# A change to a kernel

A Trainium2 kernel in Tile. Each change is traced through the code before it is run; then its result is given, and at the end why.

## The inputs

From the reference program:

~~~python
kernel_name = 'mk_conv_seq_d1_conv_nchw512_3e84c6'
def setup_inputs(seed: int = 0):
    np.random.seed(seed)
    _w = jnp.asarray
    def _rec_inputs():
        import jax
        import jax.numpy as jnp
        _gk = jax.random.key(seed)
        x = -0.0001732 + 1 * jax.random.normal(jax.random.fold_in(_gk, 1), (4, 512, 48, 48), jnp.float32)
        return x
    x = _rec_inputs()
    def _L0_conv_setup():
        import math
        import jax, jax.numpy as jnp
        import numpy as np
        EPS = 1e-05
        NUM_GROUPS = 32
        def _group_norm(x, scale, bias):
            b, c, h, w = x.shape
            xr = x.reshape(b, NUM_GROUPS, c // NUM_GROUPS, h, w)
            mean = xr.mean(axis=(2, 3, 4), keepdims=True)
            var = xr.var(axis=(2, 3, 4), keepdims=True)
            xn = ((xr - mean) * jax.lax.rsqrt(var + EPS)).reshape(b, c, h, w)
            return xn * scale[None, :, None, None] + bias[None, :, None, None]
        key = jax.random.key(seed)
        ks = jax.random.split(key, 4)
        B, C, H, W = (4, 512, 48, 48)
        return {'x': jax.random.normal(ks[0], (B, C, H, W), dtype=jnp.float32), 'gn_scale': jnp.ones((C,), dtype=jnp.float32), 'gn_bias': jnp.zeros((C,), dtype=jnp.float32), 'qkv_w': jax.random.normal(ks[1], (3 * C, C), dtype=jnp.float32) * (1.0 / math.sqrt(C)), 'qkv_b': jnp.zeros((3 * C,), dtype=jnp.float32), 'proj_w': jax.random.normal(ks[2], (C, C), dtype=jnp.float32) * (1.0 / math.sqrt(C)), 'proj_b': jnp.zeros((C,), dtype=jnp.float32), 'num_heads': 8}
    _L0_conv_all = _L0_conv_setup()
    _L0_conv_in = {k: v for k, v in _L0_conv_all.items() if k in ('gn_scale', 'gn_bias', 'qkv_w', 'qkv_b', 'proj_w', 'proj_b', )}
    del _L0_conv_all
    return {
        "x": x,
        "L0_conv_gn_scale": _L0_conv_in["gn_scale"],
        "L0_conv_gn_bias": _L0_conv_in["gn_bias"],
        "L0_conv_qkv_w": _L0_conv_in["qkv_w"],
        "L0_conv_qkv_b": _L0_conv_in["qkv_b"],
        "L0_conv_proj_w": _L0_conv_in["proj_w"],
        "L0_conv_proj_b": _L0_conv_in["proj_b"],
    }
~~~

## The kernel

This version passes the check below. Parts that the changes do not touch are left out, as marked.

~~~python
import math
from collections import deque
from contextlib import ExitStack
import numpy as np
import concourse.bass as bass
import concourse.tile as tile
from concourse import mybir
from concourse._compat import with_exitstack
from concourse.masks import make_identity
F32 = mybir.dt.float32
F32R = mybir.dt.float32r
F16 = mybir.dt.float16
I32 = mybir.dt.int32
AF = mybir.ActivationFunctionType
ALU = mybir.AluOpType
AX = mybir.AxisListType
PSUM = bass.MemoryType.PSUM
DRAM = bass.MemoryType.DRAM
B, C, T = 4, 512, 48 * 48
HEADS, D = 8, 64
GROUP = C // 32
EPS = 1e-5
P = 128
NC = C // P
NPAIR = HEADS // 2
NG = B * NPAIR
NT = T // P
SCALE = float(np.float16(1.0 / math.sqrt(math.sqrt(D))))
BURST = 3
BEHIND = 2
LAG = 2
GTB = 384
GNB = T // GTB
GTPB = GTB // P
QB = 512
QBLOCKS = [(o, min(QB, T - o)) for o in range(0, T, QB)]
NQ = len(QBLOCKS)
SUM_MIN, SUM_MAX = 256.0, 60000.0
IDLE = {"sync": 62, "scalar": 27, "gpsimd": 64, "tensor": 190}
# ... lines 40 to 51 left out
):
    nc = tc.nc
    const = ctx.enter_context(tc.tile_pool(name="const", bufs=1))
    xpool = ctx.enter_context(tc.tile_pool(name="xpool", bufs=2))
    blkp = ctx.enter_context(tc.tile_pool(name="blkp", bufs=2))
    apool = ctx.enter_context(tc.tile_pool(name="apool", bufs=5))
    ppool = ctx.enter_context(tc.tile_pool(name="ppool", bufs=4))
    work = ctx.enter_context(tc.tile_pool(name="work", bufs=2))
    ps_s = ctx.enter_context(tc.tile_pool(name="ps_s", bufs=2, space=PSUM))
    ps_av = ctx.enter_context(tc.tile_pool(name="ps_av", bufs=1, space=PSUM))
    ps_m = ctx.enter_context(tc.tile_pool(name="ps_m", bufs=2, space=PSUM))
    ps_w = ctx.enter_context(tc.tile_pool(name="ps_w", bufs=1, space=PSUM))
    def load_x(b):
        chunks = []
        for c in range(NC):
            t = xpool.tile([P, T], F32, tag=f"x{c}", name=f"x_{b}_{c}")
            for h in range(2):
                cols = bass.ts(h, T // 2)
                nc.sync.dma_start(t[:, cols], x[b, bass.ts(c, P), cols])
            chunks.append(t)
        return chunks
    xs = {0: load_x(0)}
    gsc = const.tile([P, NC], F32, name="gsc")
    gbi = const.tile([P, NC], F32, name="gbi")
    bqkv = const.tile([P, 3 * NC], F32, name="bqkv")
    bproj = const.tile([P, NC], F32, name="bproj")
    wqkv = const.tile([P, NC, 3 * C], F32, name="wqkv")
    wproj = const.tile([P, NC, C], F32, name="wproj")
# ... lines 80 to 83 left out
    for part in (1, 0, 2):
# ... lines 85 to 89 left out
    ident = const.tile([P, P], F16, name="ident")
    make_identity(nc, ident)
    gmat = const.tile([P, P // GROUP, GROUP], F32, name="gmat")
# ... lines 93 to 104 left out
    mhalf = const.tile([P, NC], F32, name="mhalf")
    nc.gpsimd.memset(mhalf, -0.5)
    bqk = const.tile([P, 2 * NC], F32, name="bqk")
    nc.vector.tensor_scalar(bqk, bqkv[:, : 2 * NC], SCALE, None, ALU.mult)
    kq = []
    for s in range(2):
        ke = const.tile([P, T], F16, name=f"ke{s}")
        ko = const.tile([P, T], F16, name=f"ko{s}")
        qe = const.tile([P, T], F16, name=f"qe{s}")
        qo = const.tile([P, T], F16, name=f"qo{s}")
        vv = const.tile([P, NT, 2, D + 1], F16, name=f"vv{s}")
# ... lines 116 to 121 left out
    sums = []
    for s in range(2):
        t = const.tile([P, GTB], F32, name=f"sums{s}")
# ... lines 125 to 127 left out
    def norm_items(b):
        mv = work.tile([P, NC, 2], F32, tag="mv", name=f"mv_{b}")
        items = []
        def chunk(c):
            st = work.tile([P, GNB, 6], F32, tag="st", name=f"st_{b}_{c}")
            for j in range(GNB):
                nc.vector.bn_stats(st[:, j, :], xs[b][c][:, bass.ts(j, GTB)])
            nc.vector.bn_aggr(mv[:, c, :], st.rearrange("p j s -> p (j s)"))
        def finish():
            pm = ps_w.tile([P, NC], F32, tag="pw", name=f"gmean_{b}")
            nc.tensor.matmul(pm, gmat2, mv[:, :, 0], start=True, stop=True)
            mean = work.tile([P, NC], F32, tag="gmean", name=f"mean_{b}")
            nc.vector.tensor_copy(mean, pm)
            dev = work.tile([P, NC], F32, tag="gdev", name=f"dev_{b}")
            nc.vector.tensor_tensor(dev, mv[:, :, 0], mean, ALU.subtract)
            dev2 = work.tile([P, NC], F32, tag="gdev2", name=f"dev2_{b}")
            nc.vector.tensor_tensor(dev2, dev, dev, ALU.mult)
            var = work.tile([P, NC], F32, tag="gvar", name=f"var_{b}")
            nc.vector.tensor_tensor(var, mv[:, :, 1], dev2, ALU.add)
            pv = ps_w.tile([P, NC], F32, tag="pw", name=f"gvar_{b}")
            nc.tensor.matmul(pv, gmat2, var, start=True, stop=True)
            veps = work.tile([P, NC], F32, tag="veps", name=f"veps_{b}")
            nc.vector.tensor_scalar(veps, pv, EPS, None, ALU.add)
            rstd = work.tile([P, NC], F32, tag="rstd", name=f"rstd_{b}")
            nc.gpsimd.tensor_tensor(rstd, veps, mhalf, ALU.pow)
            ga = work.tile([P, NC], F32, tag="ga", name=f"ga_{b}")
            nc.vector.tensor_tensor(ga, rstd, gsc, ALU.mult)
            mga = work.tile([P, NC], F32, tag="mga", name=f"mga_{b}")
            nc.vector.tensor_tensor(mga, mean, ga, ALU.mult)
            gb = work.tile([P, NC], F32, tag="gb", name=f"gb_{b}")
# ... lines 158 to 163 left out
    def pair_items(g):
        b, pr = divmod(g, NPAIR)
        ke, ko, qe, qo, vv = kq[g % 2]
        hn, pw = {}, {}
        items = []
        def load_hn(key, j):
            t = blkp.tile([P, NC, GTB], F32, tag="blk", name=f"hn_{g}_{key}")
# ... lines 171 to 181 left out
        def mm(part, key, c, name):
            if c == 0:
                pw[name] = ps_w.tile([P, GTB], F32, tag="pw", name=f"{name}_{g}")
            o = part * C + pr * P
            nc.tensor.matmul(
                pw[name],
                wqkv[:, c, o : o + P],
                hn[key][:, c, :],
                start=(c == 0),
                stop=(c == NC - 1),
            )
        def project(part, key, name, done):
            for c in range(NC):
                def one(c=c):
                    mm(part, key, c, name)
                    if c == NC - 1:
                        done(pw[name])
                items.append((0.64, one))
        def put_qk(part, j, even, odd):
            def done(ps):
                col = part * NPAIR + pr
                for lo, t in ((0, even), (D, odd)):
                    nc.scalar.activation(
                        t[lo : lo + D, bass.ts(j, GTB)],
                        ps[lo : lo + D, :],
                        AF.Identity,
                        bias=bqk[lo : lo + D, col : col + 1],
                        scale=SCALE,
                    )
            return done
        def put_v(j):
            def done(ps):
                vt = work.tile([P, GTB], F16, tag="vt", name=f"vt_{g}_{j}")
                col = 2 * NPAIR + pr
                nc.scalar.activation(vt, ps, AF.Identity, bias=bqkv[:, col : col + 1])
                pt = ps_w.tile([P, GTPB, 2, D], F16, tag="pw", name=f"vtr_{g}_{j}")
                for i in range(GTPB):
                    nc.tensor.transpose(
                        pt[:, i, :, :].rearrange("p h d -> p (h d)"),
                        vt[:, bass.ts(i, P)],
                        ident,
                    )
                nc.vector.tensor_copy(vv[:, bass.ts(j, GTPB), :, 0:D], pt)
            return done
        def max_tile(j, i, s, mx):
            t0 = (j * GTPB + i) * P
            for h, (q, k) in enumerate(((qe, ke), (qo, ko))):
                lo = h * D
                pm = ps_m.tile([P, GTB], F32, tag="pm", name=f"pm_{g}_{j}_{i}_{s}_{h}")
# ... lines 231 to 238 left out
        def put_max(j, mx):
            nm = work.tile([P, 2, GTPB], F32, tag="nm", name=f"nm_{g}_{j}")
            nc.vector.tensor_reduce(nm, mx, AX.X, ALU.max, negate=True)
            hl = work.tile([P, 2, GTPB, 2], F16, tag="hl", name=f"hl_{g}_{j}")
            nc.vector.tensor_copy(hl[:, :, :, 0], nm)
            nc.vector.tensor_tensor(hl[:, :, :, 1], nm, hl[:, :, :, 0], ALU.subtract)
            pt = ps_w.tile([P, GTB], F32, tag="pw", name=f"mt_{g}_{j}")
# ... lines 246 to 258 left out
        for j in range(GNB):
# ... lines 260 to 263 left out
            def new_mx(j=j, mx=mx):
                mx[0] = work.tile([P, 2, GTPB, GNB], F32, tag="mx", name=f"mx_{g}_{j}")
            items.append((0.0, new_mx))
            for i in range(GTPB):
                for s in range(GNB):
                    items.append(
                        (0.35, lambda j=j, i=i, s=s, mx=mx: max_tile(j, i, s, mx[0]))
                    )
            items.append((0.3, lambda j=j, mx=mx: put_max(j, mx[0])))
            items.append(("block", j))
        return items
    atts = {}
    def proj_items(b, j):
        cols = bass.ts(j, GTB)
        at, pw = {}, {}
        def load():
            at[0] = blkp.tile([P, NC, GTB], F32, tag="blk", name=f"a32_{b}_{j}")
            for c in range(NC):
                nc.gpsimd.tensor_copy(at[0][:, c, :], atts[b * NPAIR + c][:, cols])
        def one(o, c):
            if c == 0:
                pw[o] = ps_w.tile([P, GTB], F32, tag="pw", name=f"pr_{b}_{j}_{o}")
            nc.tensor.matmul(
                pw[o],
                wproj[:, c, bass.ts(o, P)],
                at[0][:, c, :],
                start=(c == 0),
                stop=(c == NC - 1),
            )
            if c == NC - 1:
                xt = xs[b][o][:, cols]
                nc.vector.scalar_tensor_tensor(
                    xt, pw[o], bproj[:, o : o + 1], xt, ALU.add, ALU.add
                )
                nc.sync.dma_start(out[b, bass.ts(o, P), cols], xt)
        items = [(0.0, load)]
        for o in range(NC):
            for c in range(NC):
                items.append((0.64, lambda o=o, c=c: one(o, c)))
        return items
    def attend(g, items):
        ke, ko, qe, qo, vv = kq[g % 2]
        heads = ((ke, qe, D + 2), (ko, qo, P))
        att = apool.tile([P, T], F16, tag="att", name=f"att_{g}")
        atts[g] = att
        steps = [(j, h, s) for j in range(GNB) for h in range(2) for s in range(NT // 2)]
        total = sum(w for w, _ in items) or 1.0
        done, nxt = 0.0, 0
        pt, av, avs = {}, {}, {}
        def scores(k):
            j, h, s = steps[k]
            kk, qq, rows = heads[h]
            ps = ps_s.tile([P, 2, 512], F32, tag="ps", name=f"ps_{g}_{k}")
            for i in range(2):
                nc.tensor.matmul(
                    ps[:, i, :GTB],
                    kk[0:rows, bass.ts(2 * s + i, P)],
                    qq[0:rows, bass.ts(j, GTB)],
                    start=True,
                    stop=True,
                )
            pt[k] = ppool.tile([P, 2, GTB], F16, tag="p", name=f"p_{g}_{k}")
            nc.scalar.activation(pt[k], ps[:, :, :GTB], AF.Exp)
        def values(k):
            j, h, s = steps[k]
            if s == 0:
                av[0] = ps_av.tile([D + 1, GTB], F32, tag="av", name=f"av_{g}_{j}_{h}")
            for i in range(2):
                nc.tensor.matmul(
                    av[0],
                    vv[:, 2 * s + i, h, :],
                    pt[k][:, i, :],
                    start=(s == 0 and i == 0),
                    stop=(s == NT // 2 - 1 and i == 1),
                )
            del pt[k]
            if s < NT // 2 - 1:
                return
            if h == 0:
                avs[j] = work.tile([P, GTB], F32, tag="avs", bufs=3, name=f"avs_{g}_{j}")
# ... lines 344 to 349 left out
            inv = work.tile([P, GTB], F32, tag="inv", name=f"inv_{g}_{j}")
            nc.vector.reciprocal(inv[0:97, :], sm[0:97, :])
            for jj in (j - 1, j):
                r = 64 * (jj % 2)
                ib = work.tile([P, GTB], F32, tag="ib", name=f"ib_{g}_{jj}")
# ... lines 355 to 358 left out
                )
        n = len(steps)
        for k in range(n + LAG):
            if k < n:
                scores(k)
            share = total * (k + 1) / (n - 4)
            while nxt < len(items) and done <= share:
                w, run = items[nxt]
                run()
                done += w
                nxt += 1
            if k >= LAG:
                values(k - LAG)
        while nxt < len(items):
            items[nxt][1]()
            nxt += 1
    def merged(items, at_block):
        found = []
        for it in items:
            if it[0] == "block":
                found += at_block(it[1])
            else:
                found.append(it)
        return found
    nothing = lambda j: []
    for _, run in norm_items(0) + merged(pair_items(0), nothing):
        run()
    last = B * NPAIR - 1
    for g in range(last + 1):
        b, pr = divmod(g, NPAIR)
        items = []
        if pr == 1 and b + 1 < B:
            xs[b + 1] = load_x(b + 1)
        if pr == 2 and b + 1 < B:
            items += norm_items(b + 1)
        if g < last:
            at_block = nothing
            if pr == 0 and b > 0:
# ... lines 397 to 415 left out
):
    nc = tc.nc
    RES = NC
    const = ctx.enter_context(tc.tile_pool(name="const", bufs=1))
    xpool = ctx.enter_context(tc.tile_pool(name="xpool", bufs=1))
    qkp = ctx.enter_context(tc.tile_pool(name="qkp", bufs=3))
    vpool = ctx.enter_context(tc.tile_pool(name="vpool", bufs=1))
    apool = ctx.enter_context(tc.tile_pool(name="apool", bufs=2 * NPAIR - 1))
    ppool = ctx.enter_context(tc.tile_pool(name="ppool", bufs=3))
    work = ctx.enter_context(tc.tile_pool(name="work", bufs=2))
    small = ctx.enter_context(tc.tile_pool(name="small", bufs=2))
    dram = ctx.enter_context(tc.tile_pool(name="dram", bufs=4, space=DRAM))
    ps_s = ctx.enter_context(tc.tile_pool(name="ps_s", bufs=3, space=PSUM))
    ps_av = ctx.enter_context(tc.tile_pool(name="ps_av", bufs=1, space=PSUM))
    ps_w = ctx.enter_context(tc.tile_pool(name="ps_w", bufs=1, space=PSUM))
    hn = {}
    SPARE = {(1, 2): lambda c: ("res", RES), (1, 3): lambda c: (f"a32_{c}", 1)}
    def load_x(b, j, c, engine):
        o, n = QBLOCKS[j]
        name = f"x_{b}_{c}_{j}"
        if (b, j) in SPARE:
            tag, bufs = SPARE[b, j](c)
            t = work.tile([P, n], F32, tag=tag, bufs=bufs, name=name)
        else:
            t = xpool.tile([P, n], F32, tag=f"x{c}_{j}", name=name)
        engine.dma_start(t, x[b, bass.ts(c, P), o : o + n])
        hn[b, c, j] = t
    def load_block(b, j):
        for c in range(NC):
            load_x(b, j, c, nc.sync)
    gsc = const.tile([P, NC], F32, name="gsc")
    gbi = const.tile([P, NC], F32, name="gbi")
    bqkv = const.tile([P, 3 * NC], F32, name="bqkv")
    bproj = const.tile([P, NC], F32, name="bproj")
    wqkv = const.tile([P, NC, 3 * C], F32, name="wqkv")
# ... lines 451 to 453 left out
    nc.gpsimd.dma_start(bproj, proj_b)
    def load_w(part, cols, engine):
        cols = slice(part * C + cols.start, part * C + cols.stop)
        engine.dma_start(
            wqkv[:, :, cols], qkv_wT[:, cols].rearrange("(c p) o -> p c o", p=P)
        )
    for c in range(NC):
        for j in range(NQ):
            load_x(0, j, c, nc.scalar if c == 0 and j % 2 else nc.sync)
        if c == 0:
            load_w(1, slice(0, P), nc.scalar)
            load_w(0, slice(0, P), nc.scalar)
    load_w(1, slice(P, C), nc.sync)
    load_w(0, slice(P, C), nc.sync)
    load_w(2, slice(0, C), nc.sync)
    bv = const.tile([P, C], F32, name="bv")
    brow = dram.tile([1, C], F32, tag="brow", bufs=1, name="brow")
    nc.sync.dma_start(
        brow.rearrange("a (n p) -> a n p", p=P),
        qkv_b[:, 2 * NC :].rearrange("p n -> n p").unsqueeze(0),
    )
    nc.sync.dma_start(bv, brow.to_broadcast((P, C)))
    whi = const.tile([P, NC, C], F32R, name="whi")
    wlo = const.tile([P, NC, C], F32R, name="wlo")
    wproj = {}
    def load_wproj(c):
        wproj[c] = work.tile([P, C], F32, tag="res", bufs=RES, name=f"wproj_{c}")
        nc.sync.dma_start(wproj[c], proj_wT[bass.ts(c, P), :])
    def split_wproj(c):
        w = wproj.pop(c)
        nc.vector.tensor_copy(whi[:, c, :], w)
        nc.vector.tensor_tensor(
            wlo[:, c, :], w, whi[:, c, :].bitcast(F32), ALU.subtract
        )
    mhalf = const.tile([P, 2], F32, name="mhalf")
    nc.gpsimd.memset(mhalf, -0.5)
    ones = const.tile([P, 1], F32, name="ones")
    nc.gpsimd.memset(ones, 1.0)
    ones16 = const.tile([P, D], F16, name="ones16")
    nc.gpsimd.memset(ones16, 1.0)
    share = const.tile([P, P // GROUP, GROUP], F32, name="share")
# ... lines 495 to 505 left out
    fine = const.tile([P, 2 * QB // P], F32, name="fine")
    nc.gpsimd.memset(fine, 1.0)
    alone = [True]
    def chain_bank(name):
        if alone[0]:
            return ps_s.tile([P, 2, QB], F32, tag="ps", name=name)[:, 0, :]
        return ps_w.tile([P, QB], F32, tag="pw", name=name)
    def small_bank(name):
        return ps_w.tile([P, QB], F32, tag="pw", name=name)
    stat, coef, ab = {}, {}, {}
    ALL = range(NC)
    SQ = 32
    NGROUP = SQ // GROUP
    moments = const.tile([P, 3, SQ], F32, name="moments")
    nc.gpsimd.memset(moments, 1.0)
    def stats(b, j, c):
        if b not in stat:
            stat[b] = small.tile([P, NC, NQ, 6], F32, tag="st", bufs=1, name=f"st_{b}")
        nc.vector.bn_stats(stat[b][:, c, j, :], hn[b, c, j])
    def aggregate(b, chunks=ALL):
        for c in chunks:
            nc.vector.bn_aggr(
                moments[:, 1:, c], stat[b][:, c].rearrange("p j s -> p (j s)")
            )
    def small_tile(n, tag):
        return small.tile([P, n], F32, tag=tag, bufs=1, name=tag)
    def group_scale(b, chunks=ALL):
# ... lines 533 to 539 left out
        veps = small_tile(NGROUP, "veps")
        nc.vector.tensor_scalar(veps, grouped[:, :, 1], EPS, None, ALU.add)
        rstd = small_tile(NGROUP, "rstd")
        nc.gpsimd.tensor_tensor(rstd, veps, mhalf, ALU.pow)
        both = small_tile(SQ * 2, "both").rearrange("p (s c) -> p s c", s=2)
        spread = both.rearrange("p s (g j) -> p s g j", g=NGROUP)
        nc.vector.tensor_copy(
            spread[:, 0], grouped[:, :, 0:1].to_broadcast((P, NGROUP, GROUP))
        )
        coef[b, chunks[0]] = both, spread, rstd
    def coefficients(b, chunks=ALL):
        both, spread, rstd = coef.pop((b, chunks[0]))
        nc.vector.tensor_copy(
            spread[:, 1], rstd.unsqueeze(2).to_broadcast((P, NGROUP, GROUP))
        )
        cols = small_tile(SQ * 2, "cols").rearrange("p (s c) -> p s c", s=2)
        nc.vector.transpose(cols, both)
        cs = slice(chunks[0], chunks[-1] + 1)
        ga, mga, gb = (
            small.tile([P, NC], F32, tag=f"{n}{chunks[0] % 2}", name=f"{n}_{b}")[:, cs]
# ... lines 560 to 566 left out
    def scale_bias(c, tag, col, mg):
        ga, gb = (small_tile(1, f"{n}_{tag}") for n in ("ga", "gb"))
        nc.vector.tensor_tensor(ga, col, gsc[:, c : c + 1], ALU.mult)
        nc.vector.tensor_scalar(gb, col, mg, gbi[:, c : c + 1], ALU.mult, ALU.add)
        ab[0, c] = ga, gb
    def shifted(c, tag, mean):
        mg = small_tile(1, f"mg_{tag}")
        nc.vector.scalar_tensor_tensor(
            mg, mean, -1.0, gsc[:, c : c + 1], ALU.mult, ALU.mult
        )
        return mg
    def by_scalar(t, scale, bias):
        nc.scalar.activation(t, t, AF.Identity, bias=bias, scale=scale)
    def by_vector(t, scale, bias):
        nc.vector.tensor_scalar(t, t, scale, bias, ALU.mult, ALU.add)
    def first_group(meanwhile):
        c = 0
# ... lines 584 to 586 left out
        pv = ps_s.tile([P, 2, QB], F32, tag="ps", name="first_vars")[:, 0, 0:1]
        dev, dev2, veps, rstd = (
            small_tile(1, f"first_{n}") for n in ("dev", "dev2", "veps", "rstd")
        )
        nc.tensor.matmul(pm, by, mean, start=True, stop=True)
        nc.tensor.matmul(pv, by, var, start=True, stop=False)
        nc.vector.tensor_tensor(dev, mean, pm, ALU.subtract)
        nc.vector.tensor_tensor(dev2, dev, dev, ALU.mult)
        nc.tensor.matmul(pv, by, dev2, start=False, stop=True)
        mg = shifted(c, "a", pm)
        small_first, then = hn[0, c, NQ - 1], hn[0, c, 0]
        by_scalar(small_first, gsc[:, c : c + 1], mg)
        by_scalar(then, gsc[:, c : c + 1], mg)
        nc.vector.tensor_scalar(veps, pv, EPS, None, ALU.add)
        nc.gpsimd.tensor_tensor(rstd, veps, mhalf[:, 0:1], ALU.pow)
        meanwhile()
# ... lines 603 to 605 left out
        for j in range(1, NQ - 1):
            by_scalar(hn[0, c, j], *ab[0, c])
    def next_group(c):
        tag = "ab"[c % 2]
        def by_group(t):
            return t.rearrange("p (g j) -> p g j", g=NGROUP)
        def to_channels(t):
            return t.unsqueeze(2).to_broadcast((P, NGROUP, GROUP))
        aggregate(0, (c,))
        turned = small_tile(SQ * 3, "turned")
# ... lines 616 to 619 left out
        veps, rstd = small_tile(NGROUP, "veps"), small_tile(NGROUP, "rstd")
        nc.vector.tensor_scalar(veps, grouped[:, :, 1], EPS, None, ALU.add)
        nc.gpsimd.tensor_tensor(rstd, veps, mhalf, ALU.pow)
        means, mean_cols = small_tile(SQ, "means"), small_tile(SQ, "mean_cols")
        nc.vector.tensor_copy(by_group(means), to_channels(grouped[:, :, 0]))
        nc.vector.transpose(mean_cols, means)
        mg = shifted(c, tag, mean_cols[:, c : c + 1])
        first = hn[0, c, NQ - 1]
        by_scalar(first, gsc[:, c : c + 1], mg)
        scales, cols = small_tile(SQ, "scales"), small_tile(SQ, "cols")
        nc.vector.tensor_copy(by_group(scales), to_channels(rstd))
        nc.vector.transpose(cols, scales)
        by_scalar(first, cols[:, c : c + 1], gbi[:, c : c + 1])
        scale_bias(c, tag, cols[:, c : c + 1], mg)
        for j in range(NQ - 1):
            by_scalar(hn[0, c, j], *ab[0, c])
    def norm(b, j, c):
        t = hn[b, c, j]
        ga, gb = ab[b, c]
        nc.vector.tensor_scalar(t, t, ga, gb, ALU.mult, ALU.add)
    def piece(us, run, first=False, last=False, when=None):
        return [us, run, first, last, when, 0, NG]
    def chain_pieces(us, one, steps):
        def run(chunks):
            for c in chunks:
                one(c)
        return [
            piece(us * len(chunks), lambda chunks=chunks: run(chunks), i == 0, last)
            for i, chunks in enumerate(steps)
            for last in (i == len(steps) - 1,)
        ]
    idle_left = dict(IDLE)
    def idle_once(*engines):
        for engine in engines:
            if idle_left[engine] > 0:
                idle_left[engine] -= 1
                getattr(nc, engine).nop("place", nofuse=True)
    HALVES = (range(NC // 2), range(NC // 2, NC))
    WHOLE = (range(NC),)
    qk = {}
    def qk_steps(g, part, j, bank=None):
# ... lines 661 to 663 left out
        def one(c):
            if g not in qk:
                qk[g] = [
                    qkp.tile([P, T], F16, tag=a, name=f"{a}_{g}") for a in ("q", "k")
                ]
            if c == 0 and bank is None:
                pw[0] = chain_bank(f"pqk_{g}_{part}_{j}")
            w0 = part * C + pr * P
            for lo in (0, D):
                nc.tensor.matmul(
                    pw[0][lo : lo + D, :n],
                    wqkv[:, c, w0 + lo : w0 + lo + D],
                    hn[b, c, j],
                    start=(c == 0),
                    stop=(c == NC - 1),
                )
                idle_once("tensor")
            def evacuate():
                col = part * NPAIR + pr
                nc.vector.tensor_scalar(
                    qk[g][part][:, o : o + n],
                    pw[0][:, :n],
                    bqkv[:, col : col + 1],
                    SCALE,
                    ALU.add,
                    ALU.mult,
                )
            if bank is not None:
                return evacuate
            if c == NC - 1:
                evacuate()
        return one
    def qk_chain(g, part, j):
        n = QBLOCKS[j][1]
        steps = qk_steps(g, part, j)
        return chain_pieces(n / 600.0, steps, HALVES if n == QB else WHOLE)
    vv = {}
    def v_chain(b, half, i):
        cols = bass.ts(half, C // 2)
        pw = {}
        def one(a):
            if a == 0:
                if i == 0:
                    vv[b, half] = vpool.tile(
                        [P, NT, C // 2], F16, tag=f"v{half}", name=f"v{half}_{b}"
                    )
                pw[0] = chain_bank(f"pv_{b}_{half}_{i}").rearrange(
                    "p (a n) -> p a n", a=2
                )
            at = (i + a) * P % QB
            for c in range(NC):
                for lo in (0, D):
                    nc.tensor.matmul(
                        pw[0][lo : lo + D, a, :],
                        hn[b, c, i * P // QB][:, at + lo : at + lo + D],
                        wqkv[:, c, 2 * C + half * C // 2 :][:, : C // 2],
                        start=(c == 0),
                        stop=(c == NC - 1),
                    )
            if a == 1:
                nc.vector.tensor_tensor(
                    vv[b, half][:, i : i + 2, :],
                    pw[0],
                    bv[:, cols].unsqueeze(1).to_broadcast((P, 2, C // 2)),
                    ALU.add,
                )
        return chain_pieces(1.72, one, (range(1), range(1, 2)))
# ... lines 731 to 740 left out
    def rows_of(dram_tensor, b, j, chunks):
        o, n = QBLOCKS[j]
        found = dram_tensor[b, chunks[0] * P : (chunks[-1] + 1) * P, o : o + n]
        return found.rearrange("(m p) n -> p m n", p=P)
    def residual(b, j, chunks):
        n = QBLOCKS[j][1]
        if in_two(b, j):
            tag = f"x{chunks[0]}_{(j - NQ + 2) % 3}"
            xt = xpool.tile([P, QB], F32, tag=tag, name=f"r_{b}_{j}_{chunks[0]}")
        else:
            xt = work.tile(
                [P, QB], F32, tag="res", bufs=RES, name=f"r_{b}_{j}_{chunks[0]}"
            )
        xt = xt.rearrange("p (m n) -> p m n", n=n)
        nc.sync.dma_start(xt, rows_of(x, b, j, chunks))
        res[b, j, chunks[0]] = xt
    def in_two(b, j):
        return b == B - 1 and j >= NQ - 3
    def left_over(b, j):
        return b == B - 1 and j >= NQ - 2
    divided = [-1]
    def beside_exps():
        return range(NC - 1 if divided[0] == now[0] else NC // 2, NC)
    EARLY = range(2)
    def att32(b, j, pairs=range(NC), beside=None):
        o, n = QBLOCKS[j]
        for c in pairs:
            if left_over(b, j):
                t = xpool.tile([P, n], F32R, tag=f"x{c}_{j}", name=f"a32_{b}_{j}_{c}")
            elif in_two(b, j) and c in EARLY:
                t = xpool.tile(
                    [P, n], F32R, tag=f"x{2 * c + 1}_1", name=f"a32_{b}_{j}_{c}"
                )
            else:
                t = work.tile(
# ... lines 776 to 781 left out
            else:
                nc.scalar.copy(at32[b, j, c], source)
    def proj_chain(b, j, m, ps, pairs=range(NC)):
        n = QBLOCKS[j][1]
        steps = [(c, w) for c in pairs for w in (whi, wlo)]
        for i, (c, w) in enumerate(steps):
            nc.tensor.matmul(
                ps[:, :n],
                w[:, c, bass.ts(m, P)],
                at32[b, j, c],
                start=(i == 0),
                stop=(i == len(steps) - 1),
            )
    FIRST, LAST = range(NC - 1), range(NC - 1, NC)
    def proj_run(b, j, chunks, pairs=range(NC), bank=None):
        n = QBLOCKS[j][1]
        if bank is None:
            bank = chain_bank(f"pr_{b}_{j}_{chunks[0]}")
        places = [bank[:, i * n : (i + 1) * n] for i in range(len(chunks))]
        for m, ps in zip(chunks, places):
            proj_chain(b, j, m, ps, pairs)
        xt = res[b, j, chunks[0]]
        def evacuate():
            if pairs == LAST:
                ps = bank[:, : len(chunks) * n].rearrange("p (m n) -> p m n", n=n)
                nc.vector.tensor_tensor(xt, ps, xt, ALU.add)
            else:
                for i, m in enumerate(chunks):
                    bias = bproj[:, m : m + 1]
                    nc.vector.scalar_tensor_tensor(
                        xt[:, i], places[i], bias, xt[:, i], ALU.add, ALU.add
                    )
        def store(engine=nc.sync):
            engine.dma_start(rows_of(out, b, j, chunks), xt)
        return evacuate, store
    def proj_piece(b, j, chunks, pairs=range(NC), ahead=None):
        def run():
            evacuate, store = proj_run(b, j, chunks, pairs)
            evacuate()
            if pairs == LAST:
                finished.add((j, chunks[0]))
            if pairs != FIRST:
                loads.append((now[0] + 1, store))
            if ahead is not None:
                loads.append((now[0] + 1, ahead))
        return piece(QB / 290.0 * len(pairs) / NC, run, True, True)
    def proj_pieces(b, j):
        def ahead(k):
            if k < len(proj_list) and not in_two(b, proj_list[k][0]):
                residual(b, *proj_list[k])
        def begin():
            if in_two(b, j):
                att32(b, j, LAST)
            elif (b, j) == (B - 1, 0):
                att32(b, j, range(len(EARLY), NC))
            else:
                att32(b, j)
            if j == 0:
                ahead(0)
                ahead(1)
# ... lines 842 to 848 left out
    nothing = const.tile([1, 1], I32, name="nothing")
    nc.gpsimd.memset(nothing, 0)
    def expect_end(*engines):
        taken = nc.values_load(
            nothing[0:1, 0:1],
            engines=engines,
            min_val=0,
            max_val=1,
            skip_runtime_bounds_check_because="it is a constant",
        )
        tc.mark_branch_hint_location("fallback", taken, engines)
    open_sums = set()
    av, acc, pts, avx, sums, rowd, ibs = {}, {}, {}, {}, {}, {}, {}
    stream = []
    for g in range(NG):
        for j, (o, n) in enumerate(QBLOCKS):
            count = NT * n // QB // BURST
            stream += [(g, j, k, k == count - 1) for k in range(count)]
    per_pair = len(stream) // NG
    per_batch = per_pair * NPAIR
    def scores(u, ahead_of_last=None):
        g, j, k, _ = u
        o, n = QBLOCKS[j]
        per = QB // n
        qt, kt = qk[g]
        pt = ppool.tile([P, BURST, 2, QB], F16, tag="p", name=f"p_{g}_{j}_{k}")
        for r in range(BURST):
            if r == BURST - 1 and ahead_of_last:
                ahead_of_last()
            ps = ps_s.tile([P, 2, QB], F32, tag="ps", name=f"ps_{g}_{j}_{k}_{r}")
            for a in range(per):
                i = (k * BURST + r) * per + a
                for h in range(2):
                    rows = slice(h * D, (h + 1) * D)
                    nc.tensor.matmul(
                        ps[:, h, a * n : (a + 1) * n],
                        kt[rows, bass.ts(i, P)],
                        qt[rows, o : o + n],
                        start=True,
                        stop=True,
                    )
            nc.scalar.activation(pt[:, r], ps, AF.Exp)
        pts[u] = pt
    def values(u):
        g, j, k, last = u
        b, pr = divmod(g, NPAIR)
        o, n = QBLOCKS[j]
        per = QB // n
        pt = pts.pop(u)
        if k == 0:
            if j == 0:
                atts[g] = apool.tile([P, T], F16, tag="att", name=f"att_{g}")
            av[0] = ps_av.tile([P, QB], F32, tag="av", name=f"av_{g}_{j}")
        for r in range(BURST):
            for a in range(per):
                i = (k * BURST + r) * per + a
                for h in range(2):
                    lo = h * D
                    nc.tensor.matmul(
                        av[0][lo : lo + D, :n],
                        vv[b, pr // 2][:, i, pr % 2 * P + lo : pr % 2 * P + lo + D],
                        pt[:, r, h, a * n : (a + 1) * n],
                        start=(i == 0),
                        stop=(i == NT - 1),
                    )
        if last and u is not stream[-1]:
            avx[g, j] = work.tile([P, QB], F32, tag="avx", name=f"avx_{g}_{j}")
            nc.vector.tensor_copy(avx[g, j][:, :n], av[0][:, :n])
    joins = deque()
    def add(u):
        g, j, k, last = u
        pt = pts[u]
        if k == 0:
            acc[g, j] = [pt]
            return
        if j >= NQ - 2 and g == NG - 1 and (last or j == NQ - 1):
            acc[g, j].append(pt)
            return
        before = acc[g, j][0]
        if k == 1:
            acc[g, j] = [
                work.tile(
                    [P, BURST, 2, QB], F16, tag="acc", bufs=1, name=f"acc_{g}_{j}"
                )
            ]
        t = acc[g, j][0]
        nc.vector.tensor_tensor(t, before, pt, ALU.add)
        if last:
            acc[g, j] = [t[:, :1]]
            def join(r):
                nc.vector.tensor_tensor(t[:, 0], t[:, 0], t[:, r], ALU.add)
            for r in range(1, BURST - 1):
                join(r)
            joins.append(lambda: join(BURST - 1))
    def add_up(g, j, bank=None, more=False):
        o, n = QBLOCKS[j]
        per = QB // n
        sl = bank
        if bank is None:
            sl = ps_av.tile([P, QB], F32, tag="av", name=f"sl_{g}_{j}")
# ... lines 949 to 954 left out
        for i, (t, r, a) in enumerate(steps):
            for h in range(2):
                lo = h * D
                nc.tensor.matmul(
                    sl[lo : lo + D, :n],
                    ones16,
                    t[:, r, h, a * n : (a + 1) * n],
                    start=(i == 0 and (g, j) not in open_sums),
                    stop=(i == len(steps) - 1 and not more),
                )
        if more:
            acc[g, j] = []
            open_sums.add((g, j))
        return sl
    def rows(g, j, sl):
        o, n = QBLOCKS[j]
        sx = work.tile([P, QB], F32, tag="rows", name=f"slx_{g}_{j}")
        nc.vector.tensor_copy(sx[:, :n], sl[:, :n])
        sm = small.tile([P, 2, QB // P], F32, tag="sums", name=f"sums_{g}_{j}")
        for h in range(2):
            nc.sync.dma_start(sm[:, h, : n // P], sx[h * D : h * D + 1, :n])
        sums[g, j] = sm
        return sx
    def divide_here(g, j, source, products, engine):
        o, n = QBLOCKS[j]
        inv = work.tile([P, QB], F32, tag="rows", name=f"inv_{g}_{j}")
        nc.vector.reciprocal(inv[:, :n], source[:, :n])
        engine.tensor_tensor(
            atts[g][:, o : o + n], products[:, :n], inv[:, :n], ALU.mult
        )
    def check_sums(g, j):
        n = QBLOCKS[j][1]
        sm = sums[g, j][:, :, : n // P]
        ok = fine.rearrange("p (h i) -> p h i", h=2)[:, :, : n // P]
        for op, limit in ((ALU.is_ge, SUM_MIN), (ALU.is_le, SUM_MAX)):
            t = small.tile([P, 2, QB // P], F32, tag="in", name=f"in_{g}_{j}")
            t = t[:, :, : n // P]
            nc.gpsimd.tensor_scalar(t, sm, limit, None, op)
            nc.gpsimd.tensor_tensor(ok, ok, t, ALU.mult)
    def invert(g, j):
        n = QBLOCKS[j][1]
        per = n // P
        inv = small.tile([P, 2, QB // P], F32, tag="inv", name=f"inv_{g}_{j}")
        nc.vector.reciprocal(inv[:, :, :per], sums[g, j][:, :, :per])
        row = dram.tile([2, QB], F32, tag="row", name=f"row_{g}_{j}")
        nc.sync.dma_start(
            row[:, :n].rearrange("h (p i) -> p h i", i=per), inv[:, :, :per]
        )
        rowd[g, j] = row
    def spread(g, j):
        n = QBLOCKS[j][1]
        row = rowd.pop((g, j))
        ib = work.tile([P, QB], F32, tag="rows", name=f"ib_{g}_{j}")
        for h in range(2):
            nc.sync.dma_start(
                ib[h * D : (h + 1) * D, :n], row[h : h + 1, :n].to_broadcast((D, n))
            )
        ibs[g, j] = ib
    def divide(g, j):
        divided[0] = now[0]
        o, n = QBLOCKS[j]
        nc.gpsimd.tensor_tensor(
            atts[g][:, o : o + n],
            avx.pop((g, j))[:, :n],
            ibs.pop((g, j))[:, :n],
            ALU.mult,
        )
    beside = []
    def put(pieces, after=0, need=NG):
        for p in pieces:
            p[5], p[6] = after, need
        beside.extend(pieces)
    def put_run(run, *args, when=None, after=0):
        put([piece(0.05, lambda: run(*args), when=when)], after)
    def reload(b, j):
        def run():
            load_block(b, j)
            n = now[0] + 3
            for c in range(NC):
                tasks.append((n, 0.65, lambda c=c: stats(b, j, c)))
            if j == NQ - 1:
                tasks.append((n, 0.65, lambda: aggregate(b)))
                power = lambda: group_scale(b)
                powers.add(power)
                tasks.append((n, 1.2, power))
                tasks.append((n, 0.9, lambda: coefficients(b)))
                for jj in range(NQ):
                    for c in range(NC):
                        run = lambda jj=jj, c=c: normalize(b, jj, c)
                        tasks.append((n, 0.55, run))
        loads.append((now[0] + 1, run))
    def normalize(b, j, c):
        norm(b, j, c)
        normed[b, j, c] = now[0]
    def do_tasks(room):
        while tasks and tasks[0][0] <= now[0] and room > 0:
            if tasks[0][2] in powers and copies_next():
                break
            _, us, run = tasks.popleft()
            run()
            room -= us
    powers = set()
    def copies_next():
        return any(p[0] == 0.0 and p[5] <= now[0] for p in beside[:2])
    def put_qk(g, part, blocks=range(NQ)):
        for j in blocks:
            put(qk_chain(g, part, j), (g - 2) * per_pair - 1, g)
    def put_v(b, half, tiles=range(0, NT, 2)):
        for i in tiles:
            g = b * NPAIR + 2 * half
            pieces = v_chain(b, half, i)
            last = (b, i * P // QB, NC - 1)
            if half == 0:
                pieces[0][4] = lambda last=last: normed.get(last, now[0]) < now[0]
            put(pieces, (g - 2) * per_pair + 1, g)
    ends = [i for i, u in enumerate(stream) if u[3]]
    projs = {(b, j): proj_pieces(b, j) for b in range(B) for j in range(NQ)}
    def ready(b, j):
        if b < B - 1:
            return BEHIND + 6
        return BEHIND + (4 if j == NQ - 3 else 5)
    def put_convert(b, j):
        end = ends[((b + 1) * NPAIR - 1) * NQ + j]
        put(projs[b, j][0], end + ready(b, j))
    def put_proj(b, j, ahead=None):
        end = ends[((b + 1) * NPAIR - 1) * NQ + j]
        for p in projs[b, j][1]:
            if ahead:
                put_run(*ahead.pop(0))
            put([p], end + ready(b, j) + 1)
    def put_first(b, j, ahead):
        for jj, chunks in proj_list:
            if jj == j:
                if ahead:
                    put_run(*ahead.pop(0))
                put([proj_piece(b, j, chunks, FIRST)])
    for b in range(B):
# ... lines 1092 to 1107 left out
        tiles = {j: range(o // P, (o + n) // P, 2) for j, (o, n) in enumerate(QBLOCKS)}
        for j in early:
            put_v(b, 1, tiles[j])
        if b == B - 1:
# ... lines 1112 to 1115 left out
            THIRD = range(len(EARLY), NC - 1)
# ... lines 1117 to 1124 left out
            ]
            ahead.append((att32, b, NQ - 2, THIRD))
            for j in range(NQ):
                put_proj(old, j, ahead)
# ... lines 1129 to 1161 left out
            put_proj(old, NQ - 1)
        put_qk(g + 4, 1)
        put_qk(g + 4, 0)
        put_qk(g + 5, 1)
        put_qk(g + 5, 0)
    busy = ppool.tile([P, 2, QB], F16, tag="p", name="busy")
    nc.vector.memset(busy[:, 0, :], 1.0)
    def keep_busy(count, idle):
        for _ in range(count):
            nc.tensor.matmul(
                idle, busy[:, 0, :P], busy[:, 0, :], start=True, stop=True
            )
    keep_busy(16, ps_av.tile([P, QB], F32, tag="av", name="idle"))
    for j in range(NQ):
        stats(0, j, 0)
    aggregate(0, (0,))
    def meanwhile():
        keep_busy(4, ps_av.tile([P, QB], F32, tag="av", name="idle_again"))
        stats(0, 0, 1)
    first_group(meanwhile)
    eight = [(1, j) for j in (NQ - 1, *range(NQ - 1))] + [(0, j) for j in range(8 - NQ)]
    banks = [
        t[:, i, :]
        for k in range(3)
        for t in (ps_s.tile([P, 2, QB], F32, tag="ps", name=f"ps_{k}"),)
        for i in range(2)
    ]
    banks.append(ps_av.tile([P, QB], F32, tag="av", name="first_av"))
    banks.append(small_bank("first_w"))
    chains = [qk_steps(0, *a, bank) for a, bank in zip(eight, banks)]
    for c in range(NC):
        if c + 1 < NC:
            for j in range(NQ):
                if (j, c) != (0, 0):
                    stats(0, j, c + 1)
            next_group(c + 1)
        for i, chain in enumerate(chains):
            evacuate = chain(c)
            if c == NC - 1 and i % 2 == 1:
                before()
                evacuate()
            before = evacuate
    for j in range(8 - NQ, NQ):
        for p in qk_chain(0, 0, j):
            p[1]()
    for i in range(0, NT, 2):
        for p in v_chain(0, 0, i):
            p[1]()
    alone[0] = False
    credit = [0.0]
    kinds = mybir.EngineType
    def issue():
        us, run = beside.pop(0)[:2]
        run()
        credit[0] -= us
    def fill(n):
        idle = beside and beside[0][4] and not beside[0][4]()
        if ended(n - 1):
            room = 1.1 if idle else 0.0
        elif ended(n - BEHIND - 1) or ended(n - BEHIND - 2):
            room = 1.1 if idle else 0.5
        else:
            room = 2.4 if idle else 1.1
        do_tasks(room)
        rate, work = 0.0, 0.0
        for us, _, _, _, _, _, need in beside:
            work += us
            left = min(need * per_pair, len(stream) - 4) - n
            rate = max(rate, work / max(left, 1))
        credit[0] = min(credit[0] + rate, 4.0)
        closed = False
        while beside:
            us, _, first, last, when, after, _ = beside[0]
            if after > n or (first and closed) or (when and not when()):
                break
            if us > 0.1 and credit[0] < (0.0 if first and last else us / 2):
                break
            issue()
            closed = closed or last
    def wanted(g):
        while any(p[6] <= g for p in beside):
            while loads:
                loads.popleft()[1]()
            while tasks:
                tasks.popleft()[2]()
            issue()
            credit[0] = max(credit[0], 0.0)
    ended = lambda n: 0 <= n < len(stream) and stream[n][3]
    end = len(stream)
    soon = ends[-3:-1]
    def block_at(n):
        return stream[n][:2] if ended(n) and n not in soon else None
    def load_due(n):
        while loads and loads[0][0] <= n:
            loads.popleft()[1]()
    for n in range(end):
# ... lines 1258 to 1263 left out
        inside = n - BEHIND == soon[1]
        scores(stream[n], (lambda: values(stream[n - BEHIND])) if inside else None)
        if summed:
            rows(*summed, add_up(*summed))
            load_due(n)
        if inside:
            expect_end(kinds.DVE)
        if n > 0:
            add(stream[n - 1])
        filled = summed or n - BEHIND - 1 in soon
        if filled:
# ... lines 1275 to 1288 left out
        if n - BEHIND in soon:
            g, j = stream[n - BEHIND][:2]
            sx = rows(g, j, add_up(g, j))
            if n - BEHIND == soon[1]:
                divide_here(g, j, sx, avx[g, j], nc.gpsimd)
# ... lines 1294 to 1306 left out
    def last_banks(name):
        return ps_s.tile([P, 2, QB], F32, tag="ps", name=name)
# ... lines 1309 to 1312 left out
    add_up(g, j, sl, more=True)
    add(stream[-1])
    expect_end(kinds.PE)
    values(stream[-1])
    add_up(g, j, sl)
    ahead, todo = todo[: len(beside)], todo[len(beside) :]
    assert len(todo) == NC + 2 and len(ahead) in (1, 2)
    def last_run(k, bank=None):
        return proj_run(b, *k, LAST, bank)
    def beyond(k, name, tag):
        bank = chain_bank(name)
        _, store = last_run(k, bank)
        t = xpool.tile([P, QB], F32, tag=tag, name=f"beyond_{name}")
        xt = res[b, k[0], k[1][0]].rearrange("p m n -> p (m n)")
        def copy():
            nc.scalar.copy(t, bank)
        def finish():
            nc.gpsimd.tensor_tensor(xt, t, xt, ALU.add)
            return store
        return copy, finish
    expect_end(kinds.SP)
    inv = work.tile([P, QB], F32, tag="rows", name=f"inv_{g}_{j}")[:, :n]
# ... lines 1335 to 1342 left out
    for i, k in enumerate(todo[:NC]):
        if i % 2 == 0:
            banks = last_banks(f"rest_{i}")
        ends_of.append(last_run(k, banks[:, i % 2, :]))
    expect_end(kinds.Activation)
    att32(b, j, LAST)
    if len(ahead) > 1:
        copy, later = beyond(ahead[1], "ahead_1", "x1_3")
        copy()
    every = fine.shape[1] + n
    fines = work.tile([P, QB], F32, tag="rows", name="fines")[:, :every]
    nc.gpsimd.tensor_scalar(fines[:, :n], inv, 1.0 / SUM_MAX, None, ALU.is_ge)
    ok = work.tile([P, QB], F32, tag="avx", name="ok")[:, :n]
    nc.gpsimd.tensor_scalar(ok, inv, 1.0 / SUM_MIN, None, ALU.is_le)
    nc.gpsimd.tensor_tensor(fines[:, :n], fines[:, :n], ok, ALU.mult)
    nc.gpsimd.tensor_copy(fines[:, n:], fine)
    if len(ahead) > 1:
        store_ahead = later()
    last_av = ps_av.tile([P, QB], F32, tag="av", name="last_av")
    for k, bank in zip(todo[NC:], (held[:, 1, :], last_av)):
        ends_of.append(last_run(k, bank))
    good = small.tile([P, 1], F32, tag="good", bufs=1, name="good")
    pf = small_bank("count")[:1, :1]
    for i, (evacuate, store) in enumerate(ends_of):
        evacuate()
        store(nc.scalar if i % 2 else nc.sync)
        if i == NC:
            nc.vector.tensor_reduce(good, fines, AX.X, ALU.add)
            nc.tensor.matmul(pf, good, ones, start=True, stop=True)
    if len(ahead) > 1:
        store_ahead()
    nc.vector.tensor_scalar(flag, pf, P * every - 0.5, None, ALU.is_lt)
@with_exitstack
def group_norm_attention(ctx: ExitStack, tc: tile.TileContext, *args):
    nc = tc.nc
    keep = ctx.enter_context(tc.tile_pool(name="keep", bufs=1))
    flag = keep.tile([1, 1], I32, name="flag")
# ... lines 1380 to 1399 left out
):
    import concourse.bacc as bacc
    from concourse.bass_utils import run_bass_kernel_spmd
    def columns(v):
        return np.ascontiguousarray(np.asarray(v).reshape(-1, P).T)
# ... lines 1405 to 1414 left out
    args = [
        nc.dram_tensor(n, a.shape, mybir.dt.from_np(a.dtype), kind="ExternalInput").ap()
        for n, a in arrays.items()
    ]
    out = nc.dram_tensor("out_dram", (B, C, T), F32, kind="ExternalOutput").ap()
# ... lines 1420 to 1424 left out
~~~

## The check

Each version is built for the chip and then run in the instruction-level simulator with its race detector on. The run must end, and the outputs must be finite and agree with the reference within bounds. A version can fail by a data race, a semaphore race, a deadlock, NaN or inf, wrong values, a read of memory that it has not written, or a refusal by the build. The simulator fills memory that was never written with NaN and refuses most reads of bytes that still belong to an earlier tile. Tile gives a tile its slot at its first write; tiles of one tag take their slots in the order in which the code first writes them, while other ready work may be reordered; a deadlock over slots is found when the kernel is built.

## Change 1, to the kernel above

~~~diff
--- before.py
+++ after.py
@@ -1204,7 +1204,43 @@
     for j in range(8 - NQ, NQ):
         for p in qk_chain(0, 0, j):
             p[1]()
-    for i in range(0, NT, 2):
+    def v_row(half_bank, b, half, i, part, first, last):
+        rows = slice(part * D, (part + 1) * D)
+        bankv = half_bank.rearrange("p (a n) -> p a n", a=2)
+        out = []
+        for a in range(2):
+            at = (i + a) * P % QB
+            for c in range(NC):
+                out.append((bankv[:, a, :], hn[b, c, i * P // QB][rows, at : at + P],
+                    wqkv[rows, c, 2 * C + half * C // 2 :][:, : C // 2],
+                    first and a == 0 and c == 0, last and a == 1 and c == NC - 1))
+        return out
+    MODE = 1
+    for i in range(0, NT - 2, 4):
+        slot = ps_s.tile([P, 2, QB], F32, tag="ps", name=f"vp_{i}")
+        if i == 0:
+            vv[0, 0] = vpool.tile([P, NT, C // 2], F16, tag="v0", name="v0_0")
+        prev = None
+        for step in range(2):
+            la = v_row(slot[:, 0, :], 0, 0, i, step, step == 0, step == 1)
+            lb = v_row(slot[:, 1, :], 0, 0, i + 2, 1 - step, step == 0, step == 1)
+            got = []
+            for xa, xb in zip(la, lb):
+                for o_, w_, m_, st, sp in (xa, xb):
+                    got.append(nc.tensor.matmul(o_, w_, m_, start=st, stop=sp))
+            if step == 0:
+                prev = got[-2:]
+                firsts = None
+            elif MODE:
+                pass
+        for q in range(2):
+            nc.vector.tensor_tensor(
+                    vv[0, 0][:, i + 2 * q : i + 2 * q + 2, :],
+                    slot[:, q, :].rearrange("p (a n) -> p a n", a=2),
+                    bv[:, 0 : C // 2].unsqueeze(1).to_broadcast((P, 2, C // 2)),
+                    ALU.add,
+                )
+    for i in range(NT - 2, NT, 2):
         for p in v_chain(0, 0, i):
             p[1]()
     alone[0] = False
~~~

### Trace

1. The diff has one hunk, in the prologue of the second kernel function, after the first q/k chains.
- It adds `v_row`, which lists 8 matmuls: output `bankv[:, a, :]` (128 partitions × 256 fp32), stationary `hn[...][rows, at : at + P]`, moving `wqkv[rows, c, ...]`, with `rows` a 64-partition half of the contraction.
- It adds a loop `range(0, NT - 2, 4)` that takes a `ps_s` tile of tag "ps" (two banks) and creates `vv[0, 0]` (tag "v0") at i = 0. It interleaves chains `la` (bank 0) and `lb` (bank 1) over two steps.
- It adds two VectorE adds per trip, from `slot` and `bv` into `vv[0, 0]`.
- The old `v_chain` loop now runs only i = 16. No explicit semaphores are touched.

2. Coverage. T = 2304, NT = 18. The loop runs i = 0, 4, 8, 12 and writes tiles i..i+1 (q = 0) and i+2..i+3 (q = 1), so tiles 0 to 15. `v_chain(0, 0, 16)` writes 16 and 17. It creates `vv` only under `if i == 0`, so it finds the tile made in the new loop, with the same tag, shape and dtype. All 18 tiles are written before `values` reads them.

3. Indices into `hn`. QBLOCKS has widths 512, 512, 512, 512, 256.
- i = 0: `la` uses block 0 with at = 0, 128; `lb` (i = 2) uses block 0 with at = 256, 384.
- i = 8: block 1024 // 512 = 2 with at = 0, 128; `lb` (i = 10) uses block 2 with at = 256, 384.
- i = 12: block 3; `lb` (i = 14) uses 1792 // 512 = 3 with at = 256, 384, ending at column 512.

All slices lie inside their tiles. These `hn[0, c, j]` tiles were normalised in place by `first_group` and `next_group`, earlier in program order. The v columns of `wqkv`, 1024 to 1279, come from `load_w(2, slice(0, C), nc.sync)`, and `bv` from its broadcast DMA.

4. Operand legality. Both operands are fp32 in SBUF and start at the same partition, 0 or 64. The Trainium skill, "TensorE: Matmul & The Clock Gate", states that the row tile position follows the start partition of both operands and may be 0, 32, 64 or 96. K = 64, M = 128, N = 256 fp32 is 1 KiB, inside one bank. The add reads one PSUM input on VectorE and writes fp16 to SBUF. Nothing here breaks an operand rule.

5. PSUM slots. `ps_s` has three slots of two banks; with `ps_av` and `ps_w` that is 8 banks, unchanged. Each `vp_i` is released after its two adds, which wait only on its own matmuls and on `bv`. The chain for i = 16 takes a "ps" tile through `chain_bank` while `alone[0]` is true. No slot cycle forms.

6. Start flags. Does the region a = 1 ever get a clean start? In bank 0, `start` is true only for step 0, a = 0, c = 0. The Trainium skill, "PSUM — Partial Sum Buffer", states that such a matmul clears the written-bits of the whole 2 KiB bank on the quadrants it writes, and that a later matmul without the flag overwrites where the bit is clear. With M = 128 all four quadrants are cleared.
- Step 0, a = 0: c = 0 overwrites columns 0 to 255, and c = 1..3 add.
- Step 0, a = 1: c = 0 finds clear bits on columns 256 to 511 and overwrites, and c = 1..3 add.
- Step 1: no start, all bits set, so all 8 matmuls add.

Bank 1 gets its own start at step 0. The two column ranges are disjoint, which is the idiom that page allows. This suspicion closes on `first and a == 0 and c == 0`.

7. Arithmetic. Bank 0 sums part 0 and then part 1; bank 1 sums part 1 and then part 0. Each covers 4 chunks × 128 channels. If every matmul landed in sequence, the values would equal those of `v_chain` up to fp32 rounding.

8. Row tiles per bank. The old chain split the output partitions (`pw[0][lo : lo + D, a, :]`) with a full 128-row contraction, so it used column tiles. The new one splits the contraction, so it uses row tiles. The TensorE order on one trip is:
- Step 0: (bank 0, rows 0-63), (bank 1, rows 64-127), eight times.
- Step 1: (bank 0, rows 64-127), (bank 1, rows 0-63), eight times.

Within a step each bank sees one row tile only, the same arrangement as `scores`, where h picks both the rows and the bank.

9. The step boundary. Is anything between the row-0 and the row-64 writes of one bank? Number the matmuls 1 to 32.
- Number 15 writes bank 0, columns 256-511, from rows 0-63.
- Number 16 writes bank 1, columns 256-511, from rows 64-127.
- Number 17 writes bank 0, columns 0-255, from rows 64-127.
- Number 18 writes bank 1, columns 0-255, from rows 0-63.

So each bank is written on all four quadrants from both row tiles. The PSUM page cited in step 6 states that different row tiles may not access one bank at the same time, that software must synchronise them, and that two such writes into one bank × quadrant raise the collision error. It also warns that disjoint addresses in one bank × quadrant still collide.

10. Does queue order close it? Matmuls start and complete in program order, but matmuls on different row tiles run concurrently, so program order does not mean that one ends before the next starts. For bank 0, number 16 sits between 15 and 17 on the row tile of 17, but it only started a few nanoseconds after 15, and no wait ties 17 to the completion of 15. For bank 1, numbers 16 and 18 have number 17 between them, which finishes after 16 yet runs alongside 18. The margin on silicon may be favourable, but it is timing and not synchronisation.

11. Does Tile add the wait? For two TensorE writes Tile gives queue order only, and a safe form is one PSUM tile per row tile. Here both row tiles share `slot[:, q, :]`. The code collects `prev = got[-2:]`, the last two matmuls of step 0, which are exactly the instructions step 1 would wait on. But `prev` is never used, and `elif MODE:` holds only `pass`. No other engine's instruction and no wait or drain stands between the steps.

12. Remaining places. The adds read `slot` after the last write to their bank (number 31 for bank 0, number 32 for bank 1) through Tile's cross-engine wait, and both run on VectorE. Slot reuse across trips goes through the release after the adds. The removed `v_chain` trips carried no explicit waits, and `v_chain` never calls `idle_once`, so those counts are unchanged. SBUF use is the same. The lines of `group_norm_attention` and `kernel` are partly left out and do not bear on this.

13. Weighing. Coverage, indices, start flags, slots and sums all close. The open fault is the pair of row tiles writing one bank with no wait, present on every trip and first met at i = 0, between numbers 15 and 17. It is a PSUM bank conflict, and the forecast is a data race. A refusal at build for the same conflict ranks second. A pass is possible if the intervening matmul counts as enough separation.

Verdict before the run: it fails with a data race (chance of passing: 33 in 100).

### Result

The version failed with a data race.

~~~text
PsumBankConflict: PSUM bank conflict (core 0): PE WRITE(vp_0_513) and the earlier PE WRITE(vp_0_513) both use PSUM bank 0, partitions 0-31, and nothing orders them: the earlier instruction is PE instruction #138 and engine PE is only synchronized with PE instructions through #103. PSUM collision: two Tensor Engine matmuls from different row tiles (stationary operands at SBUF partitions 0 and 64, tiling mode 64x128) write the same PSUM bank quadrant (partitions 0-127 and 0-127) without ordering. The PE array runs different row tiles of one tiling mode concurrently; on trn2 this is NRT error 1004 (PSUM_COLLISION) at 4 or more fp32 columns per matmul and silently wrong sums at 1-2 columns.
Prior Instruction I-529 :  PE Matmult out=[dt.float32@vp_0_513_set+256:[[1024, 128], [1, 256]]] in=[dt.float32@wqkv_100_set+5632:[[6144, 64], [1, 256]], dt.float32@x_0_3_0_137_set+128:[[512, 64], [1, 128]]] start_tensor_calc=False stop_tensor_calc=False tile_size=(64, 128) tile_position=(0, 0) 
Current Instruction I-531 :  PE Matmult out=[dt.float32@vp_0_513_set:[[1024, 128], [1, 256]]] in=[dt.float32@wqkv_100_set+394240:[[6144, 64], [1, 256]], dt.float32@x_0_0_0_105_set+32768:[[512, 64], [1, 128]]] start_tensor_calc=False stop_tensor_calc=False tile_size=(64, 128) tile_position=(64, 0) 
~~~

## Trying a fix

Steps 9 to 11 found this. I-529 is number 15, `vp_0` columns 256-511 from partition 0; I-531 is number 17, columns 0-255 from partition 64. PE is synchronized only through #103, not #138. Each row tile needs its own bank, with the halves summed on VectorE.

~~~diff
--- before.py
+++ after.py
@@ -1216,29 +1216,27 @@
                     first and a == 0 and c == 0, last and a == 1 and c == NC - 1))
         return out
-    MODE = 1
-    for i in range(0, NT - 2, 4):
+    for i in range(0, NT - 2, 2):
         slot = ps_s.tile([P, 2, QB], F32, tag="ps", name=f"vp_{i}")
         if i == 0:
             vv[0, 0] = vpool.tile([P, NT, C // 2], F16, tag="v0", name="v0_0")
-        prev = None
-        for step in range(2):
-            la = v_row(slot[:, 0, :], 0, 0, i, step, step == 0, step == 1)
-            lb = v_row(slot[:, 1, :], 0, 0, i + 2, 1 - step, step == 0, step == 1)
-            got = []
-            for xa, xb in zip(la, lb):
-                for o_, w_, m_, st, sp in (xa, xb):
-                    got.append(nc.tensor.matmul(o_, w_, m_, start=st, stop=sp))
-            if step == 0:
-                prev = got[-2:]
-                firsts = None
-            elif MODE:
-                pass
-        for q in range(2):
-            nc.vector.tensor_tensor(
-                    vv[0, 0][:, i + 2 * q : i + 2 * q + 2, :],
-                    slot[:, q, :].rearrange("p (a n) -> p a n", a=2),
-                    bv[:, 0 : C // 2].unsqueeze(1).to_broadcast((P, 2, C // 2)),
-                    ALU.add,
-                )
+        la = v_row(slot[:, 0, :], 0, 0, i, 0, True, True)
+        lb = v_row(slot[:, 1, :], 0, 0, i, 1, True, True)
+        for xa, xb in zip(la, lb):
+            for o_, w_, m_, st, sp in (xa, xb):
+                nc.tensor.matmul(o_, w_, m_, start=st, stop=sp)
+        low = work.tile([P, QB], F32, tag="rows", name=f"vlow_{i}")
+        low = low.rearrange("p (a n) -> p a n", a=2)
+        nc.vector.tensor_tensor(
+            low,
+            slot[:, 0, :].rearrange("p (a n) -> p a n", a=2),
+            bv[:, 0 : C // 2].unsqueeze(1).to_broadcast((P, 2, C // 2)),
+            ALU.add,
+        )
+        nc.vector.tensor_tensor(
+            vv[0, 0][:, i : i + 2, :],
+            slot[:, 1, :].rearrange("p (a n) -> p a n", a=2),
+            low,
+            ALU.add,
+        )
     for i in range(NT - 2, NT, 2):
         for p in v_chain(0, 0, i):
~~~

Bank 0 now sees only rows 0-63 and bank 1 only rows 64-127; reuse of a slot waits for the adds. Eight trips cover tiles 0 to 15. Each add reads one PSUM operand. `low` borrows the existing "rows" tag at its existing size, so SBUF does not grow. The remaining risk is the single `start` per bank, whose second half relies on cleared written-bits, and a check of `stop`; both look sound. Chance of passing: 89 in 100.

The patched version passed the check.

The run confirms that one row tile per bank clears the conflict and that the start flags and the borrowed "rows" tile hold; it was not run on a chip. The patch cures the fault and keeps the two row tiles side by side. It gives up summing both halves in PSUM: each pair of tiles takes two VectorE adds, not one. "Each row tile needs its own bank" is too strong: a completion wait between the steps would also order the writes. The printed code shows no other place to mend.

## Why change 1 failed

The rule that decides is in the message and in the Trainium skill, "PSUM — Partial Sum Buffer": writes from different row tiles of one tiling mode into one bank and quadrant need software to order them, even at disjoint columns. Before the change `v_chain` contracted over all 128 rows and split only the output partitions, so it had no second row tile. By that page an overlap at 256 columns raises an error on a chip; whether this pair overlaps there was not run.

The trace in hindsight. Steps 9 to 11 decided it: step 9 numbered the two writes that the message reports, step 10 saw that program order does not mean that one matmul ends before the next starts, and step 11 found `prev` unused.

The result settles the doubts of step 13: one intervening matmul does not count as ordering, and the conflict came from the simulator's race detector rather than from the build. The bank 1 pair of step 10, numbers 16 and 18, was not reported because the run stopped earlier; in the patched version neither bank changes its row tile within a trip. Step 3 rested partly on left-out lines of `first_group` and `next_group` for the normalisation of `hn`.

To carry over. When a change makes matmuls from different row tiles write one PSUM bank and quadrant, whether they add to the same columns or use separate ones, list the row tile of each write per bank and quadrant. Where the writes are of one tiling mode, look for a completion wait or drain wherever the row tile changes, or give each row tile its own bank. Program order on TensorE, even with another matmul in between, does not supply that wait.
